# A change to a kernel

A Trainium2 kernel in raw Bass. Each change is traced through the code before it is run; then its result is given, and at the end why.

## The inputs

The reference program's inputs, by name, type and shape:

~~~text
x: float32 [32, 128, 128]
fside_Bx1x1024x16_0: float32 [32, 1, 128, 16]
cond_1024: float32 [32, 128]
L0_cond_W: float32 [128, 128]
L0_cond_fc_bias: float32 [128]
L0_attn_c: float32 [16, 64, 8]
L0_attn_Wq: float32 [128, 128]
L0_attn_bq: float32 [128]
L0_attn_Wk: float32 [128, 128]
L0_attn_bk: float32 [128]
L0_attn_Wv: float32 [128, 128]
L0_attn_bv: float32 [128]
L0_attn_Wo: float32 [128, 128]
L0_attn_bo: float32 [128]
L0_attn_rel_table: float32 [127, 16]
L0_cond2_W: float32 [128, 256]
L0_cond2_b: float32 [128]
L0_cond2_alpha: float32 [128]
L0_ffn_Wg: float32 [8, 128]
L0_ffn_ln_scale: float32 [8, 128]
L0_ffn_ln_bias: float32 [8, 128]
L0_ffn_W1: float32 [8, 128, 32]
L0_ffn_b1: float32 [8, 32]
L0_ffn_W2: float32 [8, 32, 128]
L0_ffn_b2: float32 [8, 128]
L1_cond_Wx: float32 [128, 512]
L1_cond_Wh: float32 [128, 512]
L1_cond_b: float32 [512]
L1_attn_omega: float32 [64, 64]
L1_attn_wq: float32 [1024, 128]
L1_attn_wk: float32 [1024, 128]
L1_attn_wv: float32 [1024, 128]
L1_attn_wo: float32 [128, 1024]
L1_attn_bo: float32 [128]
L1_cond2_Wx: float32 [128, 512]
L1_cond2_Wh: float32 [128, 512]
L1_cond2_b: float32 [512]
L1_ffn_Wr: float32 [128, 16]
L1_ffn_br: float32 [16]
L1_ffn_W1: float32 [16, 128, 128]
L1_ffn_b1: float32 [16, 128]
L1_ffn_g1: float32 [16, 128]
L1_ffn_be1: float32 [16, 128]
L1_ffn_W2: float32 [16, 128, 128]
L1_ffn_b2: float32 [16, 128]
L2_cond_Wx: float32 [128, 512]
L2_cond_Wh: float32 [128, 512]
L2_cond_b: float32 [512]
L2_attn_W_q: float32 [128, 128]
L2_attn_W_dkv: float32 [128, 32]
L2_attn_W_uk: float32 [32, 128]
L2_attn_W_uv: float32 [32, 128]
L2_attn_W_o: float32 [128, 128]
L2_attn_ln_gamma: float32 [32]
L2_attn_ln_beta: float32 [32]
L2_cond2_W_z: float32 [128, 128]
L2_cond2_U_z: float32 [128, 128]
L2_cond2_C_z: float32 [128, 128]
L2_cond2_b_z: float32 [128]
L2_cond2_W_r: float32 [128, 128]
L2_cond2_U_r: float32 [128, 128]
L2_cond2_C_r: float32 [128, 128]
L2_cond2_b_r: float32 [128]
L2_cond2_W: float32 [128, 128]
L2_cond2_U: float32 [128, 128]
L2_cond2_C: float32 [128, 128]
L2_cond2_b: float32 [128]
L2_ffn_ew: float32 [6, 3]
L2_ffn_act_w: float32 [6]
L2_ffn_We: float32 [20, 128, 128]
L2_ffn_be: float32 [20, 128]
L2_ffn_Wq: float32 [6, 128, 128]
L2_ffn_Wk: float32 [6, 128, 128]
L2_ffn_Wv: float32 [6, 128, 128]
L2_ffn_Wo: float32 [6, 128, 128]
L2_ffn_ln_g: float32 [128]
L2_ffn_ln_b: float32 [128]
L3_cond_weight: float32 [128, 128]
L3_attn_Wq: float32 [128, 128]
L3_attn_Wk: float32 [128, 128]
L3_attn_Wv: float32 [128, 128]
L3_attn_Wo: float32 [128, 128]
L3_cond2_router_W: float32 [256, 8]
L3_cond2_router_bias: float32 [8]
L3_cond2_w1: float32 [128, 256]
L3_cond2_w3: float32 [128, 256]
L3_cond2_w2: float32 [256, 128]
L3_cond2_W1e: float32 [8, 128, 128]
L3_cond2_W2e: float32 [8, 128, 128]
L3_ffn_Wp: float32 [128, 128]
L3_ffn_sim_matrix: float32 [8, 128]
L3_ffn_temperature: float32 []
L3_ffn_W1: float32 [8, 128, 512]
L3_ffn_b1: float32 [8, 512]
L3_ffn_W2: float32 [8, 512, 128]
L3_ffn_b2: float32 [8, 128]
~~~

## The kernel

This version passes the check below. Parts that the changes do not touch are left out, as marked.

~~~python
import math
from contextlib import ExitStack, contextmanager
import numpy as np
import concourse.bass as bass
from concourse import mybir
F32 = mybir.dt.float32
ALU = mybir.AluOpType
ACT = mybir.ActivationFunctionType
AX_X = mybir.AxisListType.X
P = 128
NB = 32
NTOK = NB * P
# ... lines 13 to 50 left out
class Core:
    def __init__(self, nc, ctx):
# ... lines 53 to 57 left out
        self.gates = ctx.enter_context(nc.sbuf_tensor("gates", [P, NB * 16], F32))
# ... lines 59 to 63 left out
        self.const = View(self.ctile, "const")
# ... lines 65 to 70 left out
    before = nc.snapshot_sems()
# ... lines 72 to 82 left out
def past(eng, sem, value):
    if not isinstance(value, int) or value > 0:
        eng.wait_ge(sem, value)
def tok(t, n):
    return bass.ds(t, n)
def low_rank_stage(core, dram, rel):
    nc, w, ps = core.nc, core.pack(0), core.ps
    with stage_scope(nc) as ctx:
        sb = lambda name, shape: ctx.enter_context(nc.sbuf_tensor("lr_" + name, shape, F32))
# ... lines 92 to 104 left out
            sp.dma_start(core.ctile[:, :], dram["const"]).then_inc(core.loaded["const"], 16)
# ... lines 106 to 108 left out
        def _(pool):
            pool.memset(core.fill[:, :], 0.0).then_inc(core.filled, 1)
            pool.wait_ge(core.loaded["f"], 16)
            def copy(b, p, first):
                if not first:
                    pool.wait_ge(gram_done, b - 1)
                pool.tensor_copy(factor[:, p, :], core.b[0:16, tok(b * P, P)]).then_inc(factor_ready, 1)
# ... lines 116 to 140 left out
        def _(dve):
# ... lines 142 to 150 left out
            def split_bias(h):
# ... lines 152 to 154 left out
                first, second = left[:, 0, :].unsqueeze(1), left[:, 1, :].unsqueeze(1)
# ... lines 156 to 158 left out
                dve.tensor_tensor(first, whole, parts[0], ALU.subtract).then_inc(split, 1)
                dve.wait_ge(split, done + 2)
                dve.tensor_copy(parts[1], first).then_inc(split, 1)
                dve.wait_ge(split, done + 3)
                dve.tensor_tensor(second, first, parts[1], ALU.subtract).then_inc(split, 1)
# ... lines 164 to 173 left out
        def _(act):
            act.wait_ge(shift_ready, 1)
            with act.Fori(0, NB // 2) as i:
                for p in range(2):
                    b = i * 2 + p
                    act.wait_ge(y_done, b + 1)
                    act.activation(core.a[:, tok(b * P, P)], ps[:, 2 + p, 0:P], ACT.Gelu,
                                   bias=shift[:, tok(b, 1)]).then_inc(gelu_done, 1)
def attention_stage(core, name, steps, unroll, heads, cfg, next_load=None):
    nc, ps, const = core.nc, core.ps, core.const
# ... lines 184 to 194 left out
    with stage_scope(nc) as ctx:
        sb = lambda n, shape: ctx.enter_context(nc.sbuf_tensor(f"{name}_{n}", shape, F32))
# ... lines 197 to 203 left out
        parts, tm, ident16 = [ctx.enter_context(nc.sbuf_tensor(f"{name}_{n}", [P, P], B16))
# ... lines 205 to 249 left out
        def _(pool):
# ... lines 251 to 253 left out
            pool.tensor_copy(pick[:, :, :], const("top_pick").unsqueeze(2).broadcast_to([P, 4, P])).then_inc(
# ... lines 255 to 261 left out
            def split_max(st):
                n = st.n
                tops, rest, none = [tile[:, :].rearrange("p (g t) -> p g t", g=4) for tile in (mt, left, nothing)]
                part = [parts[:, :].rearrange("p (g c) -> p g c", g=4)[:, :, 4 * k:4 * k + 4] for k in range(3)]
# ... lines 266 to 269 left out
                pool.tensor_tensor(part[0], tops, none, ALU.add).then_inc(s["split"], 1)
                pool.wait_ge(s["split"], n * 3 + 1)
                pool.tensor_tensor(rest, tops, part[0], ALU.subtract).then_inc(s["split"], 1)
                pool.wait_ge(s["split"], n * 3 + 2)
                pool.tensor_tensor(part[1], rest, none, ALU.add).then_inc(s["split"], 1)
                pool.wait_ge(s["split"], n * 3 + 3)
                pool.tensor_tensor(part[2], rest, part[1], ALU.subtract).then_inc(s["parts_ready"], 1)
# ... lines 277 to 493 left out
        def _(dve):
# ... lines 495 to 504 left out
            def normalise(st):
# ... lines 506 to 514 left out
                if not two:
                    dve.tensor_tensor(o[:, :].rearrange("p (h g d) -> p h g d", g=2, d=dh), by_tile(turned, 0, dh),
                                      scale.broadcast_to([P, 8, 2, dh]), ALU.mult).then_inc(s["context_ready"], 1)
                else:
                    tiles = turned.rearrange("p (g b r c) -> p g b r c", g=4, b=2, r=2)[:, :, :, :, 0:dh]
                    over = rs[:, :].rearrange("p (g b r) -> p g b r", g=4, b=2).unsqueeze(4)
                    dve.tensor_tensor(o[:, :].rearrange("p (b g r d) -> p g b r d", b=2, g=4, r=2), tiles,
                                      over.broadcast_to([P, 4, 2, 2, dh]), ALU.mult).then_inc(s["context_ready"], 1)
# ... lines 523 to 536 left out
def plain_attention(core, k, rel=None):
    w, const, ps = core.pack(k), core.const, core.ps
    with_bias = rel is not None
    def cfg(nc, ctx, s, name, qt, km, ot):
# ... lines 541 to 553 left out
        def pool(pool, st):
            n, m = st.n, st.m
            past(pool, s["v_done"], n - 1)
            pool.tensor_copy(src[:, m % 2, :], core.a[:, tok(n * P, P)]).then_inc(s["source_ready"], 1)
# ... lines 558 to 573 left out
        def dve_k(dve, st, bank, head_mask):
            n, m = st.n, st.m
            dve.wait_ge(s["qk_done"], n + 1)
            dve.scalar_tensor_tensor(out=km[:, m % 2, :, :], in0=ps[:, bank, P:2 * P].unsqueeze(1).broadcast_to([P, 4, P]),
                                     scalar=bk, in1=head_mask.unsqueeze(2).broadcast_to([P, 4, P]),
                                     op0=ALU.add, op1=ALU.mult).then_inc(s["k_ready"], 1)
        def dve_out(dve, st, bank):
            n, m = st.n, st.m
            xb = core.x[:, tok(n * P, P)]
# ... lines 583 to 586 left out
        if with_bias:
            def bias_turned(pe, out, g):
                for part in range(3):
                    pe.matmul(out, ident16[:, :], rel[:, part, g * BANK:(g + 1) * BANK].rearrange(
                        "p (t j) -> p t j", t=4), start=(part == 0), stop=False, skip_group_check=True)
# ... lines 592 to 601 left out
AHEAD = 4
# ... lines 603 to 618 left out
def in_group(bank, k, gates=1):
    return bank[:, 0:gates * AHEAD * NB].rearrange("p (g t b) -> p g t b", g=gates, t=AHEAD)[:, :, k % AHEAD, :]
# ... lines 621 to 624 left out
class Wave:
    def __init__(self, i, c):
        self.i, self.c = i, c
    def s(self, offset=0):
        return self.i * WAVE_PERIOD + (self.c + offset)
    def every4(self, lag):
# ... lines 631 to 637 stand in the diff
    with eng.Fori(0, (last - first) // WAVE_PERIOD) as i:
        for c in range(first, first + WAVE_PERIOD):
            body(Wave(i, c), False)
    for c in range(last, end):
        body(Wave(0, c), True)
FIRST_LAG, FIRST_KNOWN = 16, 28
def leaky_experts_lstm_stage(core, next_load):
    nc, ps, const = core.nc, core.ps, core.const
    w, v = core.pack(1), core.pack(2)
    NE, NH = 8, 256
    ALL, TURN, OUT = 4, 5, 6
    HIDDEN, ROUTED, UNITS, TURNED, OUTPUT = 4, 5, 7, 9, 10
    NEWTON = 12
    I32, B16 = mybir.dt.int32, mybir.dt.bfloat16
    FILLS = (2, 3, 2, 3)
    with stage_scope(nc) as ctx:
        sb = lambda n, shape, t=F32: ctx.enter_context(nc.sbuf_tensor(f"first_{n}", shape, t))
        sem = lambda n: nc.alloc_semaphore("first_" + n)
        ring = sb("leaky_states", [P, WAVE_PERIOD, NB])
        leak, half_b = sb("leak_twice", [P, 1]), sb("half_bias", [P, 1])
        gl, gz, pre_act = (sb(n, [P, 1, NB]) for n in ("leaky_tanh", "gz", "pre_act"))
        rhs = sb("router_centre_hidden", [P, NE + P + NH])
# ... lines 660 to 662 left out
        lg, hot, g = sb("scores", [P, NE]), sb("hot", [P, NE]), sb("gate", [P, P])
        best, first = sb("best", [P, 1]), sb("first", [P, 1])
        sq = sb("square", [P, P + 1])
        var, half_var, inv, part = (sb(n, [P, 1]) for n in ("variance", "half_variance", "inverse", "part"))
# ... lines 667 to 675 left out
        pick = sb("gate_pick", [96, 4, AHEAD, NB], B16)
        s = {n: sem(n) for n in [
# ... lines 678 to 680 left out
            "hot_ready", "unit_ready", "masked_ready", "turn_done", "gelu_ready", "gt_ready", "out_done", "stored",
            "z_done", "th_ready", "parts", "c_ready", "gate_ready", "tc_ready", "h_ready", "const_ready"]}
        block = ctx.enter_context(nc.Block())
        def tile_at(st, lag, known):
            if (st.c - lag) % 4 or known and not 0 <= (st.c - lag) // 4 < NB:
                return None
            return st.every4(lag)
# ... lines 688 to 691 left out
        def run(eng, body):
            wave_loop(eng, body, FIRST_KNOWN, P - AHEAD, P + FIRST_LAG)
        def ring_tile(st, lag):
            m = (st.c - lag) // 4 % 4
            return ring[:, 4 * m:4 * m + 4, :].rearrange("p t b -> p (t b)")
        def leaky_state(st):
            return const("cond").unsqueeze(1) if st.c == 0 else ring[:, (st.c - 1) % WAVE_PERIOD, :].unsqueeze(1)
# ... lines 699 to 702 left out
        def _(pool):
# ... lines 704 to 706 left out
            def newton(tile):
                at = tile * NEWTON
# ... lines 709 to 711 left out
                for r in range(3):
                    pool.tensor_tensor(part[:, :], inv[:, :], inv[:, :], ALU.mult).then_inc(s["newton"], 1)
                    pool.wait_ge(s["newton"], at + (4 * r + 2))
                    pool.tensor_tensor(part[:, :], part[:, :], half_var[:, :], ALU.mult).then_inc(s["newton"], 1)
                    pool.wait_ge(s["newton"], at + (4 * r + 3))
                    pool.tensor_tensor(part[:, :], part[:, :], newton_const[:, 1:2], ALU.add).then_inc(s["newton"], 1)
                    pool.wait_ge(s["newton"], at + (4 * r + 4))
                    last = pool.tensor_tensor(inv[:, :], inv[:, :], part[:, :], ALU.mult)
# ... lines 720 to 729 left out
        def _(pe):
            wait_pack(pe, core, 1)
            def leaky_pre(quad, base):
                lo = 2 + quad % 2
                pe.matmul(ps[:, lo, 0:AHEAD * NB].rearrange("p (t b) -> p t b", t=AHEAD), w("WzT"),
                          positions(core.x, base, AHEAD), start=True, stop=False, skip_group_check=True)
            def leaky(st):
                past(pe, s["leaky_ready"], st.s())
                lo = st.c % 4 * NB
                pe.matmul(ps[:, 2 + st.c // 4 % 2, lo:lo + NB].unsqueeze(1), w("WhT"), leaky_state(st), start=False,
                          stop=True, skip_group_check=True).then_inc(s["leaky_z_done"], 1)
            def lstm(st):
                past(pe, s["h_ready"], st.s(-FIRST_LAG))
                state = const("cond").unsqueeze(1) if st.c == FIRST_LAG else positions(core.a, st.s(-FIRST_LAG - 1))
# ... lines 744 to 748 left out
            def lstm_pre(st):
                k, bank = st.c % 4, (st.c // 4 + 1) % 2
                if k == 0:
                    pe.wait_ge(s["stored"], st.every4(FIRST_LAG - 4) + 1)
# ... lines 753 to 761 left out
            def hidden(st, tile):
# ... lines 763 to 767 left out
                pe.matmul(ps[:, ALL, 0:NE + P + NH], ring_tile(st, HIDDEN), rhs[:, :], start=True, stop=True).then_inc(
# ... lines 769 to 773 left out
                past(pe, s["gt_ready"], tile)
# ... lines 775 to 777 left out
            def output(tile):
                pe.wait_ge(s["gelu_ready"], tile + 1)
                pe.wait_ge(s["gt_ready"], tile + 1)
                past(pe, s["stored"], tile)
# ... lines 782 to 825 left out
        def _(act):
            act.wait_ge(s["leak_ready"], 2)
            def lstm_tanh(st):
                act.wait_ge(s["z_done"], st.s(1 - FIRST_LAG))
                act.activation(th[:, :, :], ps[:, st.c // 4 % 2, :].rearrange(
                    "p (g t b) -> p g t b", g=4, t=AHEAD)[:, :, st.c % 4, :], ACT.Tanh).then_inc(s["th_ready"], 1)
# ... lines 832 to 842 left out
            def square(tile):
# ... lines 844 to 846 left out
                act.activation(sq[:, 0:P], ps[:, ALL, NE:NE + P], ACT.Square, scale=P ** -0.5).then_inc(
                    s["square_ready"], 1)
                act.activation(lg[:, :], ps[:, ALL, 0:NE], ACT.Copy).then_inc(s["scores_ready"], 1)
            def gelu(tile):
# ... lines 851 to 853 left out
                act.activation(gt[:, :], ps[:, TURN, NH:NH + P], ACT.Copy).then_inc(s["gt_ready"], 1)
# ... lines 855 to 871 left out
        def _(dve):
# ... lines 873 to 883 left out
            def fold(st):
# ... lines 885 to 888 left out
                if st.c == 1:
                    dve.wait_ge(s["shifts_done"], 1)
                    dve.tensor_tensor(b1[:, :], ps[:, TURN, 0:2], w("b1"), ALU.add).then_inc(s["folded"], 1)
                    dve.tensor_copy(rhs[:, 0:NE], w("WgT")).then_inc(s["folded"], 1)
                    dve.tensor_copy(rhs[:, NE:NE + P], const("center")).then_inc(s["folded"], 1)
                if st.c == 2:
                    dve.wait_ge(s["folded"], 11)
                    dve.wait_ge(s["centred_done"], 1)
                    dve.tensor_copy(rhs[:, NE + P:], ps[:, ALL, 0:NH]).then_inc(s["folded"], 1)
# ... lines 898 to 903 left out
            def prepare(st):
                if st.c == 6:
                    for base in (0, 32, 64):
                        dve.tensor_copy(pick[base:base + 4, :, :, :], const("gate_pick", rows=4).rearrange(
                            "p (g b) -> p g b", g=4).unsqueeze(2).broadcast_to([4, 4, AHEAD, NB])).then_inc(
# ... lines 909 to 936 left out
            def state(st):
                dve.wait_ge(s["gate_ready"], st.s(1 - FIRST_LAG))
                dve.wait_ge(s["tc_ready"], st.s(1 - FIRST_LAG))
                dve.tensor_tensor(positions(core.a, st.s(-FIRST_LAG)), tc[:, :].unsqueeze(1), og[:, :].unsqueeze(1),
# ... lines 941 to 961 left out
            def route(tile):
                dve.wait_ge(s["scores_ready"], tile + 1)
                dve.tensor_reduce(best[:, :], lg[:, :], AX_X, ALU.max).then_inc(s["route"], 1)
                dve.wait_ge(s["route"], tile * 3 + 1)
                dve.scalar_tensor_tensor(out=hot[:, :], in0=lg[:, :], scalar=best[:, :], in1=const("tie8"),
                                         op0=ALU.is_equal, op1=ALU.mult).then_inc(s["route"], 1)
                dve.wait_ge(s["route"], tile * 3 + 2)
                dve.tensor_reduce(first[:, :], hot[:, :], AX_X, ALU.max).then_inc(s["route"], 1)
                dve.wait_ge(s["route"], tile * 3 + 3)
                past(dve, s["turn_done"], tile)
                dve.tensor_scalar(g[:, 0:NE], hot[:, :], first[:, :], None, ALU.is_equal).then_inc(s["hot_ready"], 1)
            def units(tile):
                dve.wait_ge(s["inv_ready"], tile + 1)
                past(dve, s["masked_ready"], tile)
                dve.scalar_tensor_tensor(out=u[:, :], in0=ps[:, ALL, NE + P:NE + P + NH], scalar=inv[:, :],
# ... lines 977 to 980 left out
                dve.tensor_tensor(um[:, :].rearrange("p (e h) -> p e h", e=NE),
                                  u[:, :].rearrange("p (e h) -> p e h", e=NE),
                                  g[:, 0:NE].unsqueeze(2).broadcast_to([P, NE, 32]), ALU.mult).then_inc(
                    s["masked_ready"], 1)
            def store(tile):
                dve.wait_ge(s["out_done"], tile + 1)
                xs = positions(core.x, tile * 4, AHEAD)
                dve.tensor_tensor(xs, ps[:, OUT, 0:P].rearrange("p (t b) -> p t b", t=AHEAD), xs, ALU.add).then_inc(
                    s["stored"], 1)
            def body(st, known):
# ... lines 991 to 1006 left out
                tile = tile_at(st, OUTPUT, known)
                if tile is not None:
                    store(tile)
                if known:
                    fold(st)
                    prepare(st)
            run(dve, body)
def lstm_experts_lstm_stage(core, dram):
    nc, ps, const = core.nc, core.ps, core.const
# ... lines 1016 to 1025 stand in the diff
    B16 = mybir.dt.bfloat16
    gates = core.gate(NE)
    with stage_scope(nc) as ctx:
        sb = lambda n, shape, t=F32: ctx.enter_context(nc.sbuf_tensor(f"wave_{n}", shape, t))
        sem = lambda n: nc.alloc_semaphore("wave_" + n)
        th = sb("gates_tanh", [P, 4, HALF])
        og, c2, fc, ic, tc = (sb(n, [P, HALF]) for n in ("output_gate", "c_twice", "fc", "ic", "tc"))
        hb = sb("state_by_batch", [P, P])
        ring = sb("states", [P, 2, WAVE_PERIOD, NB])
        xq = sb("inputs", [P, 2, 2, AHEAD * NB])
# ... lines 1036 to 1038 left out
        pick = sb("group_pick", [96, P], B16)
        w1 = sb("w1_centred", [P, NE * P])
        b1_parts = sb("b1_parts", [P, 3, NE])
        b1_left = sb("b1_left", [P, 2, NE])
        b1_half = sb("b1_half", [P, 3, NE], B16)
        b1_rows = sb("b1_rows", [P, NE * P], B16)
        ones = sb("ones", [P, P], B16)
# ... lines 1046 to 1053 stand in the diff
        newton_const = sb("newton_constants", [P, 2, 4])
        unit = sb("unit", [P, 1])
        u = sb("units", [P, 2, BANK])
        ht = sb("hidden_turned", [P, 2, BANK])
        acc = sb("acc", [P, 2, 4, P])
        two = sb("sum_of_two", [P, 2, P])
        total_in = sb("sum_of_four", [P, 2, P])
        gt = sb("gates_turned", [P, 2, P])
        s = {n: sem(n) for n in [
# ... lines 1063 to 1065 left out
            "logits_done", "lg_ready", "route", "dist_tanh", "gates_ready", "gt_done", "gt_ready",
            "h_done", "square_ready", "summed", "eps_ready", "const_ready", "shift_ready", "guess_ready", "newton",
            "inv_ready", "unit_ready", "turn_done", "gelu_ready", "y_done", "y_added", "two_ready", "sum_ready",
            "total_done", "stored"]}
        block = ctx.enter_context(nc.Block())
        def item(st, lag, known):
            if known and not 0 <= st.c - lag < 4 * NB:
                return None
            return st.s(-lag), st.every4(lag), (st.c - lag) % 4
# ... lines 1075 to 1084 stand in the diff
            return [j for j in range(2) if 0 <= st.c - WAVE_LAG * (1 - j) < P]
        def half_of(tile, name, half):
            return tile(name).rearrange("p (g f) -> p g f", g=4)[:, :, half * HALF:(half + 1) * HALF]
        def quad(st):
            m = st.c // 4 % 4
            return slice(4 * m, 4 * m + 4)
# ... lines 1091 to 1094 left out
        def _(pool):
# ... lines 1096 to 1099 left out
            unit_quad = unit[:, :].unsqueeze(2).broadcast_to([P, AHEAD, NB])
            def input_quad(j, time, parity):
                xs = positions(core.x, time, AHEAD)
                pool.tensor_tensor(xq[:, j, parity, :].rearrange("p (t b) -> p t b", t=AHEAD), xs,
                                   unit_quad, ALU.mult).then_inc(s["x_earlier" if j else "x_later"], 1)
            def inputs(st, known):
# ... lines 1106 to 1108 left out
                if not known or 0 <= st.c + 4 - WAVE_LAG < P:
                    pool.wait_ge(s["stored"], st.every4(WAVE_LAG - 4) + 1)
                    input_quad(0, st.s(4 - WAVE_LAG), (st.c // 4 + 1) % 2)
            def keep(time, m):
                states = ring[:, 0, 4 * m:4 * m + 4, :]
                pool.tensor_tensor(positions(core.a, time, AHEAD), states, unit_quad, ALU.mult).then_inc(s["kept"], 1)
            def source(st, tile):
                m = (st.c - HSRC) // 4 % 4
                pool.wait_ge(s["h_ready"], tile * 4 + 4)
                states = ring[:, 1, 4 * m:4 * m + 4, :]
                pool.tensor_tensor(src[:, m, :].rearrange("p (t b) -> p t b", t=AHEAD), states,
                                   unit_quad, ALU.mult).then_inc(s["source_ready"], 1)
            def tile_gates(tile, m, group):
                pool.wait_ge(s["gates_ready"], group + 1)
                past(pool, s["y_added"], tile * 4 - 4)
                past(pool, s["gt_done"], tile - 1)
                pool.tensor_copy(g[:, m, 0:NE].unsqueeze(1), gates[:, tok(tile, 1), :]).then_inc(s["g_ready"], 1)
            def newton(n, q):
                m, at = q % 2, n * NEWTON
                hv, y, z = half_var[:, m, :], inv[:, m, :], part[:, m, :]
# ... lines 1129 to 1150 left out
            def body(st, known):
                it = item(st, UNIT, known)
                if it is not None:
                    newton(it[0], it[2])
                it = item(st, SUM, known)
                if it is not None and it[2] == 3:
                    tile_sum(it[0], it[1], (st.c - SUM) // 4 % 2)
                if st.c % 4 == 0:
                    inputs(st, known)
                tile = tile_at(st, KEPT, known)
                if tile is not None:
                    pool.wait_ge(s["h_ready"], st.s(-3))
                    keep(st.s(-KEPT), (st.c // 4 - 1) % 4)
                tile = tile_at(st, HSRC, known)
                if tile is not None:
                    past(pool, s["h_done"], tile * 4 - 12)
# ... lines 1167 to 1173 stand in the diff
            keep(P - AHEAD, 3)
        @block.tensor
        def _(pe):
            wait_pack(pe, core, 3)
            def bias(st, known):
                early = known and st.c + 1 < WAVE_LAG
                if known and st.c + 1 in (0, WAVE_LAG):
                    pe.wait_ge(s["halved"], 3 if early else 6)
                    pe.wait_ge(s["bias_ready"], 4 if early else 5)
                pe.matmul(ps[:, (st.c + 1) % 2, :], pick[0:68, :], bias_w[0:68, int(early), :].unsqueeze(
                    1).broadcast_to([68, 2, 4 * HALF]), start=True, stop=False, skip_group_check=True)
# ... lines 1185 to 1189 left out
            def inputs(st, known):
                js = running(st, known)
                if st.c % 4 == 0:
                    if 0 in js:
                        pe.wait_ge(s["x_later"], st.every4(WAVE_LAG) + 1)
# ... lines 1195 to 1200 left out
            def recurrent(st, known):
                past(pe, s["h_ready"], st.s())
                for half in range(2):
                    for j in running(st, known):
                        first = known and st.c == WAVE_LAG * (1 - j)
                        state = const("cond") if first else ring[:, j, (st.c - 1) % WAVE_PERIOD, :]
# ... lines 1207 to 1212 left out
            def fold(st):
# ... lines 1214 to 1219 left out
                if st.c == 4:
                    pe.wait_ge(s["folded"], 1)
                    pe.matmul(ps[:, FOLD_BIAS, 0:NE], const("center"), w("b1"), start=True, stop=True).then_inc(
                        s["fold_done"], 1)
                if st.c == 7:
                    pe.wait_ge(s["split"], 6)
                    pe.wait_ge(s["lg_ready"], 1)
                    pe.wait_ge(s["folded"], NQ + 1)
                    for e in range(NE):
                        last = pe.matmul(ps[0:3, FOLD[e // 4], (e % 4) * P:(e % 4 + 1) * P], b1_parts[:, :, e],
                                         const("ident"), start=True, stop=True)
                    last.then_inc(s["rows_done"], 1)
                if st.c == 16:
                    pe.wait_ge(s["rows_ready"], 2)
            def logits(st, tile):
                m = (st.c - LOGITS) // 4 % 4
                past(pe, s["gt_ready"], tile - 4)
                past(pe, s["stored"], tile - 5)
                if st.c == LOGITS:
                    pe.wait_ge(s["folded"], NQ + 1)
                if st.c == LOGITS + 4:
                    pe.wait_ge(s["rows_ready"], 2)
                pe.matmul(ps[:, SIDE, 0:NE], ring[:, 1, 4 * m:4 * m + 4, :].rearrange("p t b -> p (t b)"), w("Wr"),
                          start=True, stop=True).then_inc(s["logits_done"], 1)
            def gates_turn(st, tile):
                pe.wait_ge(s["g_ready"], tile + 1)
                pe.wait_ge(s["lg_ready"], tile + 5 if not isinstance(tile, int) or tile + 5 < NB else NB)
                past(pe, s["stored"], tile)
                pe.transpose(ps[:, SIDE, 0:P], g[:, (st.c - GTURN) // 4 % 2, :], const("ident")).then_inc(
                    s["gt_done"], 1)
            def total(st, tile):
                m = (st.c - TOTAL) // 4 % 2
                pe.wait_ge(s["sum_ready"], tile + 1)
                pe.wait_ge(s["gt_ready"], tile + 1)
                pe.wait_ge(s["lg_ready"], tile + 6 if not isinstance(tile, int) or tile + 6 < NB else NB)
                pe.matmul(ps[:, SIDE, 0:P], w("b2"), gt[:, m, :], start=True, stop=False)
                pe.matmul(ps[:, SIDE, 0:P], total_in[:, m, :], const("ident"), start=False, stop=True).then_inc(
                    s["total_done"], 1)
            def hidden(st, n, tile, q):
                if q == 0:
                    pe.wait_ge(s["source_ready"], tile + 1)
                past(pe, s["unit_ready"], n - 1)
                bank = HBANK + q % 2
                pe.matmul(ps[:, bank, :], ones[:, :], b1_rows[:, q * CHUNK:(q + 1) * CHUNK], start=True, stop=False,
                          skip_group_check=True)
                pe.matmul(ps[:, bank, :], src[:, (st.c - HID) // 4 % 4, :], w1[:, q * CHUNK:(q + 1) * CHUNK], start=False,
# ... lines 1266 to 1280 left out
            def fill_ends(st):
                if st.c < HID:
                    fill_clock(pe, core, 4, TURN)
                if st.c >= HID + 4 * NB + 2:
                    pe.wait_ge(s["unit_ready"], 4 * NB - 1)
                    fill_clock(pe, core, 4, HBANK)
            def body(st, known):
                recurrent(st, known)
                it = item(st, HID, known)
# ... lines 1290 to 1294 left out
                if later.c < P + WAVE_LAG:
# ... lines 1296 to 1299 left out
                tile = tile_at(st, LOGITS, known)
                if tile is not None:
                    logits(st, tile)
                tile = tile_at(st, GTURN, known)
                if tile is not None:
                    gates_turn(st, tile)
                it = item(st, TURNED, known)
                if it is not None:
                    turn(it[0], it[2])
                tile = tile_at(st, TOTAL, known)
                if tile is not None:
                    total(st, tile)
                it = item(st, OUTPUT, known)
# ... lines 1313 to 1320 left out
        def _(act):
# ... lines 1322 to 1344 left out
            def state(st, known):
                if st.c % 4 == 0:
                    if not known or WAVE_PERIOD <= st.c < P + WAVE_PERIOD:
                        act.wait_ge(s["source_ready"], st.every4(WAVE_PERIOD) + 1)
                    if not known or WAVE_LAG + WAVE_PERIOD <= st.c:
                        act.wait_ge(s["kept"], st.every4(WAVE_LAG + WAVE_PERIOD) + 1)
                act.wait_ge(s["turned_ready"], st.s(1))
                act.activation(ring[:, :, st.c % WAVE_PERIOD, :], ps[:, STATE, 0:2 * NB].rearrange(
                    "p (j b) -> p j b", j=2), ACT.Copy).then_inc(s["h_ready"], 1)
            def gates_kept(st, tile):
                m = (st.c - GTURN) // 4 % 2
                act.wait_ge(s["gt_done"], tile + 1)
                past(act, s["total_done"], tile - 1)
                act.activation(gt[0:NE, m, :], ps[0:NE, SIDE, 0:P], ACT.Copy).then_inc(s["gt_ready"], 1)
            def distance(group):
                act.wait_ge(s["route"], group * ROUTING + 12)
                act.activation(dist[:, :], dist[:, :], ACT.Tanh, scale=0.5).then_inc(s["dist_tanh"], 1)
            def body(st, known):
                gate_tanh(st)
                cell_tanh(st)
                group = group_at(st, 2, known)
                if group is not None:
                    distance(group)
                it = item(st, HID, known)
                if it is not None:
                    square(it[0], it[2])
                tile = tile_at(st, GTURN, known)
                if tile is not None:
                    gates_kept(st, tile)
                turned = item(st, TURNED, known)
# ... lines 1375 to 1381 left out
        def _(dve):
# ... lines 1383 to 1420 left out
            def fold(st):
# ... lines 1422 to 1425 left out
                if st.c == 4:
                    dve.wait_ge(s["fold_done"], NQ + 1)
                    dve.tensor_copy(b1_left[:, 0, :], ps[:, FOLD_BIAS, 0:NE]).then_inc(s["folded"], 1)
# ... lines 1429 to 1431 left out
                    for part_ in range(3):
                        link(dve.tensor_copy(b1_half[:, part_, :], left[part_]))
                        if part_ < 2:
                            link(dve.tensor_tensor(left[part_ + 1], left[part_], b1_half[:, part_, :], ALU.subtract))
# ... lines 1436 to 1443 left out
                if st.c == WAVE_LAG - 1:
# ... lines 1445 to 1460 left out
                dve.wait_ge(s["tc_ready"], st.s(1))
                for half in range(2):
                    rows = slice(half * HALF, (half + 1) * HALF)
                    last = dve.tensor_tensor(hb[rows, rows], tc[rows, :], og[rows, :], ALU.mult)
                last.then_inc(s["batch_ready"], 1)
            def logits(tile):
# ... lines 1467 to 1474 stand in the diff
                if at == 1:
                    routed(dve.tensor_tensor(hot[:, :, :], values, over(top), ALU.is_equal))
                if at == 2:
                    routed(dve.tensor_tensor(hot[:, :, :], hot[:, :, :], tie, ALU.mult))
                if at == 3:
                    routed(dve.tensor_reduce(best[:, :], hot[:, :, :], AX_X, ALU.max))
# ... lines 1481 to 1487 stand in the diff
                done = group * ROUTING + (6 * part_ + at)
# ... lines 1489 to 1498 stand in the diff
                                                        in1=values, op0=ALU.mult, op1=ALU.add))
                if part_ == 1:
                    pick_best(at, work[:, :, :], m2, hot2, routed)
                    if at == 5:
                        past(dve, s["gates_ready"], group)
                        routed(dve.tensor_tensor(dist[:, :], m1[:, :], m2[:, :], ALU.subtract))
                if part_ == 2:
                    if at == 0:
                        routed(dve.tensor_tensor(work[:, :, :], hot1[:, :, :], hot2[:, :, :], ALU.subtract))
                    if at == 1:
                        routed(dve.tensor_tensor(hot1[:, :, :], hot1[:, :, :], hot2[:, :, :], ALU.add))
                    if at == 2:
                        dve.wait_ge(s["dist_tanh"], group + 1)
                        routed(dve.tensor_tensor(work[:, :, :], work[:, :, :], over(dist), ALU.mult))
# ... lines 1513 to 1519 stand in the diff
                past(dve, s["inv_ready"], n - 1)
                dve.tensor_reduce(half_var[:, q % 2, :], sq[:, q % 2, :, :], AX_X, ALU.add).then_inc(s["summed"], 1)
            def guess(n, q):
                dve.wait_ge(s["summed"], n + 1)
                dve.tensor_scalar(shifted[:, q % 2, :], half_var[:, q % 2, :].bitcast(I32), 1, None,
                                  ALU.logical_shift_right).then_inc(s["shift_ready"], 1)
# ... lines 1526 to 1529 left out
            def units(n, q):
                dve.wait_ge(s["inv_ready"], n + 1)
                past(dve, s["turn_done"], n - 1)
                dve.tensor_tensor(u[:, q % 2, :].rearrange("p (e j) -> p e j", e=4),
                                  ps[:, HBANK + q % 2, :].rearrange("p (e j) -> p e j", e=4),
                                  inv[:, q % 2, :].unsqueeze(2).broadcast_to([P, 4, P]), ALU.mult).then_inc(
                    s["unit_ready"], 1)
            def add(st, n, tile, q):
                m = (st.c - OUTPUT) // 4 % 2
# ... lines 1539 to 1552 left out
            def store(tile):
                dve.wait_ge(s["total_done"], tile + 1)
                xs = positions(core.x, tile * 4, AHEAD)
                dve.tensor_tensor(xs, ps[:, SIDE, 0:P].rearrange("p (t b) -> p t b", t=AHEAD), xs, ALU.add).then_inc(
                    s["stored"], 1)
            def body(st, known):
# ... lines 1559 to 1561 left out
                tile = tile_at(st, LOGITS, known)
# ... lines 1563 to 1566 left out
                it = item(st, HID, known)
# ... lines 1568 to 1573 left out
                it = item(st, UNIT, known)
# ... lines 1575 to 1577 left out
                tile = tile_at(st, TOTAL, known)
                if tile is not None:
                    store(tile)
                it = item(st, OUTPUT, known)
# ... lines 1582 to 1587 left out
def gru_stage(core, next_load=None):
    nc, w, ps, const = core.nc, core.pack(5), core.ps, core.const
    with stage_scope(nc) as ctx:
        sb = lambda n, shape: ctx.enter_context(nc.sbuf_tensor(f"gru_{n}", shape, F32))
# ... lines 1592 to 1601 left out
        def state(t):
            return start_state[:, :, :] if isinstance(t, int) and t == 0 else positions(core.a, t - 1)
# ... lines 1604 to 1608 left out
        def _(pe):
# ... lines 1610 to 1615 left out
            def pre(base, parity, which):
                bank, x_w = ((R, "Wr"), (Z, "Wz"), (CAND, "W"))[which]
                out = ps[:, bank + parity, 0:AHEAD * NB].rearrange("p (t b) -> p t b", t=AHEAD)
                pe.matmul(out, const("ident"), shift[:, which:which + 1, :].broadcast_to([P, AHEAD, NB]), start=True,
                          stop=False, skip_group_check=True)
                pe.matmul(out, w(x_w), positions(core.x, base, AHEAD), start=False, stop=False,
                          skip_group_check=True)
            def recurrent(k):
                parity, lo = k // AHEAD % 2, k % AHEAD * NB
# ... lines 1625 to 1689 left out
def norm_stage(core, name, k, src, dst, m, lhs, mean, eps, gamma=None, beta=None, add_to=None, prepare=None):
    nc, ps, const = core.nc, core.ps, core.const
    with stage_scope(nc) as ctx:
        sb = lambda n, shape: ctx.enter_context(nc.sbuf_tensor(f"{name}_{n}", shape, F32))
# ... lines 1694 to 1708 left out
        def _(pe):
# ... lines 1710 to 1712 left out
            def centre(c, p):
                past(pe, s["centred_ready"], c - 1)
                pe.matmul(ps[0:m, p, :], lhs, src[:, tok(c * CHUNK, CHUNK)], start=True, stop=True).then_inc(
# ... lines 1716 to 1781 left out
def pick_first_best(dve, link, values, tie, ne, best, hot, n=NB):
# ... lines 1783 to 1787 left out
def router_stage(core, name, k, src, ne, router, gate_fn, gates, extra=None, act_fn=None, pe_first=None, next_load=None):
    nc, ps = core.nc, core.ps
    with stage_scope(nc) as ctx:
        sb = lambda n, shape: ctx.enter_context(nc.sbuf_tensor(f"{name}_{n}", shape, F32))
# ... lines 1792 to 1826 left out
def expert_stage(core, name, k, ne, gates, hidden, out_rhs, depth, rows_of, b2=None, shared=None, finish=None,
                 next_load=None, setup=None, n_hidden=None):
    nc, ps, const = core.nc, core.ps, core.const
    nj = n_hidden
    slots = 2 * max(depth, 1) if depth > 1 else 3
    with stage_scope(nc) as ctx:
        sb = lambda n, shape: ctx.enter_context(nc.sbuf_tensor(f"{name}_{n}", shape, F32))
# ... lines 1834 to 1838 left out
        s = {n: sem(n) for n in ["g_ready", "gt_done", "gt_ready", "init_done", "h_done", "h_ready", "y_done",
# ... lines 1840 to 1852 left out
        def _(pool):
            def one(c):
                past(pool, s["y_added"], c * ne)
                pool.tensor_copy(g[:, :, :], gates[:, bass.ds(c * 4, 4), :]).then_inc(s["g_ready"], 1)
# ... lines 1857 to 1860 left out
        def _(pe):
# ... lines 1862 to 1867 left out
            def one(c):
                if "pe_first" in hidden:
                    hidden["pe_first"](pe, c, bufs)
                if b2 is not None:
# ... lines 1872 to 1876 left out
                    pe.wait_ge(s["gt_ready"], c + 1)
# ... lines 1878 to 1906 left out
        def _(act):
            wait_pack(act, core, k)
            users = [max([e for e in range(ne) if first_tile(e) <= j < first_tile(e) + depth]) for j in range(nj)]
            def one(c):
                if "act_first" in hidden:
                    hidden["act_first"](act, c, bufs)
                if b2 is not None:
                    act.wait_ge(s["gt_done"], c + 1)
                    past(act, s["init_done"], c)
                    act.activation(gt[:, :, :], ps[0:ne, 4, :].rearrange("p (t j) -> p t j", t=4),
                                   ACT.Copy).then_inc(s["gt_ready"], 1)
# ... lines 1918 to 1927 left out
        def _(dve):
            wait_pack(dve, core, k)
            def one(c):
# ... lines 1931 to 1946 left out
                finish(dve, c, ps[:, 4, :]).then_inc(s["stored"], 1)
# ... lines 1948 to 1958 left out
def layer3_gates(core):
    w = core.pack(7)
    def extra(sb, sem):
        b = dict(lg=sb("scores", [P, NB, 8]), best=sb("best", [P, NB]), work=sb("work", [P, NB, 8]),
                 hot=sb("hot", [P, NB, 8]), hot2=sb("hot2", [P, NB, 8]), low=sb("low", [P, NB]),
                 cond_ready=sem("cond_ready"), second=w("rT"))
        def pool(pool):
            pool.tensor_copy(core.b[:, :].rearrange("p (b t) -> p b t", t=P),
                             core.const("cond").unsqueeze(2).broadcast_to([P, NB, P])).then_inc(b["cond_ready"], 1)
# ... lines 1968 to 1975 left out
    def gate_fn(dve, link, logits, gates, logits_done, act_done, dve_ready, b, sb):
        lg, best, work, hot, hot2, low = (b[n] for n in ("lg", "best", "work", "hot", "hot2", "low"))
# ... lines 1978 to 2035 left out
def cosine_gates(core):
    w, ps, const = core.pack(7), core.ps, core.const
# ... lines 2038 to 2059 left out
    def act_fn(act, ps_, logits_done, act_done, dve_ready, b):
# ... lines 2061 to 2071 left out
        act.activation(b["work"][:, :, :], b["work"][:, :, :], ACT.Exp).then_inc(act_done, 1)
    def gate_fn(dve, link, logits, gates, logits_done, act_done, dve_ready, b, sb):
        lg, best, work, hot, hot2 = (b[n] for n in ("lg", "best", "work", "hot", "hot2"))
# ... lines 2075 to 2099 left out
        dve.tensor_tensor(work[:, :, :], lg[:, :, :], bc(best), ALU.subtract).then_inc(dve_ready, 1)
# ... lines 2101 to 2113 left out
def linear_attention_stage(core, next_load=None):
    nc, w, ps, const = core.nc, core.pack(2), core.ps, core.const
# ... lines 2116 to 2121 left out
    with stage_scope(nc) as ctx:
        sb = lambda n, shape: ctx.enter_context(nc.sbuf_tensor(f"lin_{n}", shape, F32))
# ... lines 2124 to 2160 left out
        def _(pool):
            def body(p):
                st = p[0]
                if st is not None and st.m == 0:
                    past(pool, s["v_done"], st.n - NP)
                    pool.tensor_copy(src[:, slot(st), :], core.a[:, tok(st.u * P, P)]).then_inc(s["source_ready"], 1)
# ... lines 2167 to 2275 left out
        def _(dve):
# ... lines 2277 to 2294 left out
            def normalise(st):
# ... lines 2296 to 2305 left out
                dve.tensor_tensor(o[:, st.m % 2, :, :].rearrange("p a (h d) -> p (a h) d", h=2), total[:, :, 0:DH],
                                  inv[:, :].unsqueeze(2).broadcast_to([P, HEADS, DH]), ALU.mult).then_inc(
# ... lines 2308 to 2326 left out
    nc, w, ps, const = core.nc, core.pack(4), core.ps, core.const
# ... lines 2328 to 2338 left out
def latent_attention(core):
    w, const, ps = core.pack(4), core.const, core.ps
    def cfg(nc, ctx, s, name, qt, km, ot):
        sb = lambda n, shape: ctx.enter_context(nc.sbuf_tensor(f"{name}_{n}", shape, F32))
# ... lines 2343 to 2361 left out
        def pool(pool, st):
            n, m = st.n, st.m
            past(pool, s["v_done"], n - 1)
            pool.tensor_copy(src[:, m % 2, :], core.a[:, tok(n * P, P)]).then_inc(s["source_ready"], 1)
            pool.tensor_copy(lat[:, m % 2, :], core.b[0:32, tok(n * P, P)]).then_inc(s["source_ready"], 1)
# ... lines 2367 to 2377 left out
        def dve_k(dve, st, bank, head_mask):
            n, p = st.n, st.m % 2
            both = lambda lo: ps[:, bank, lo:lo + 2 * P].rearrange("p (t j) -> p t j", t=2)
            over = lambda c: const(c).unsqueeze(1).broadcast_to([P, 2, P])
# ... lines 2382 to 2384 left out
            dve.tensor_tensor(even[:, :, :], both(0), over("cos"), ALU.mult).then_inc(rotated, 1)
            dve.tensor_tensor(odd[:, :, :], both(2 * P), over("sin"), ALU.mult).then_inc(rotated, 1)
# ... lines 2387 to 2390 left out
            dve.tensor_tensor(km[:, p, :, :], key[:, :].unsqueeze(1).broadcast_to([P, 4, P]),
                              head_mask.unsqueeze(2).broadcast_to([P, 4, P]), ALU.mult).then_inc(s["k_ready"], 1)
# ... lines 2393 to 2430 left out
def cell_attention(core, comp, comp_bias, edge, edge_bias, turn):
    w, const, ps = core.pack(5), core.const, core.ps
    def cfg(nc, ctx, s, name, qt, km, ot):
# ... lines 2434 to 2445 left out
        def pool(pool, st):
            if st.m < PAIRS:
                past(pool, s["qk_done"], st.n - (2 * PAIRS - 1))
                pool.tensor_copy(node(st.m, 0), core.a[:, tok(st.u * (2 * P * PAIRS) + st.m * (2 * P), 2 * P)]).then_inc(
# ... lines 2450 to 2492 left out
        sb = lambda n, shape: ctx.enter_context(nc.sbuf_tensor("cellw_" + n, shape, F32))
# ... lines 2494 to 2501 left out
    nc, w, ps, const = core.nc, core.pack(6), core.ps, core.const
    with stage_scope(nc) as ctx:
        sb = lambda n, shape: ctx.enter_context(nc.sbuf_tensor(f"mod_{n}", shape, F32))
# ... lines 2505 to 2574 left out
def program(nc, dram, out):
    with ExitStack() as ctx:
# ... lines 2577 to 2594 left out
        with ExitStack() as end:
            stored = end.enter_context(nc.semaphore("stored"))
            block = end.enter_context(nc.Block())
            @block.sync
            def _(sp):
                sp.dma_start(out, core.x[:, :]).then_inc(stored, 16)
                sp.wait_ge(stored, 16)
def host_layout(i):
    f = np.float32
    part = np.arange(P)
# ... lines 2605 to 2628 left out
    c["tie16"] = np.tile(np.arange(16, 0, -1).astype(f), (P, 1))
# ... lines 2630 to 2706 left out
~~~

## The check

Each version is built for the chip and then run in the instruction-level simulator with its race detector on. The run must end, and the outputs must be finite and agree with the reference within bounds. A version can fail by a data race, a semaphore race, a deadlock, NaN or inf, wrong values, a read of memory that it has not written, or a refusal by the build. The simulator fills memory that was never written with NaN and refuses most reads of bytes that still belong to an earlier tile. The race detector takes semaphore waits and drains, with what follows from them, as order. Queue order serves between TensorE's matmuls and transposes, except in the row-tile case below; on another engine it does not order a compute instruction's write after an earlier compute instruction's read, whatever the distance. It also counts as data races, when nothing orders them, two engines on one PSUM bank and 32-partition quadrant, reads included; two matmuls from different row tiles of one tiling mode into one bank and quadrant; and two Pool instructions in which different Q7 cores both read or both write the same 16 partitions, the cores being counted from each operand's start partition. A wait on an engine's compute instruction covers its earlier compute instructions. Most reads of SBUF or PSUM bytes last written under another tensor's name are refused, padding included.

## Change 1, to the kernel above

~~~diff
--- before.py
+++ after.py
@@ -631,7 +631,7 @@
         return self.i * (WAVE_PERIOD // 4) + (self.c - lag) // 4
     def group(self, lag):
         return self.i + (self.c - lag) // WAVE_PERIOD
-WAVE_PERIOD, WAVE_LAG, WAVE_FIRST, WAVE_LAST = 16, 32, 44, P - AHEAD
+WAVE_PERIOD, WAVE_LAG, WAVE_FIRST, WAVE_LAST = 16, 24, 44, P - AHEAD
 def wave_loop(eng, body, first=WAVE_FIRST, last=WAVE_LAST, end=P + WAVE_LAG):
     for c in range(first):
         body(Wave(0, c), True)
@@ -1016,10 +1016,10 @@
     packs = [core.pack(4), core.pack(3)]
     w = core.pack(3)
     NE, NQ = 16, 4
-    HID, UNIT, TURNED, OUTPUT, SUM, TOTAL, LOGITS, GTURN, ROUTE = 18, 19, 20, 21, 22, 26, 5, 24, 18
+    HID, UNIT, TURNED, OUTPUT, SUM, TOTAL, LOGITS, GTURN, ROUTE = 10, 11, 12, 13, 14, 18, 5, 16, 10
     STATE, SIDE, HBANK, TURN, OUT = 2, 3, 4, 6, 7
-    HSRC, GSRC, KEPT = 14, 20, WAVE_LAG + AHEAD + 3
-    NEWTON, ROUTING = 11, 16
+    HSRC, GSRC, KEPT = 6, 12, WAVE_LAG + AHEAD + 3
+    NEWTON, ROUTING, PAIR = 11, 16, 2 * AHEAD
     FOLD, FOLD_BIAS = (3, 7, 4, 5), 3
     HALF = P // 2
     I32 = mybir.dt.int32
@@ -1046,8 +1046,8 @@
         src = sb("src", [P, 4, P])
         g = sb("gate", [P, 2, P])
         lg = sb("logits", [P, NB, NE])
-        m1, m2, best, dist = (sb(n, [P, 4]) for n in ("first", "second", "best", "distance"))
-        hot1, hot2, work = (sb(n, [P, 4, NE]) for n in ("hot1", "hot2", "work"))
+        m1, m2, best, dist = (sb(n, [P, 2]) for n in ("first", "second", "best", "distance"))
+        hot1, hot2, work = (sb(n, [P, 2, NE]) for n in ("hot1", "hot2", "work"))
         sq = sb("square", [P, 2, 4, P + 1])
         half_var, inv, part = (sb(n, [P, 2, 4]) for n in ("half_variance", "inverse", "part"))
         shifted = sb("variance_shifted", [P, 2, 4], I32)
@@ -1075,10 +1075,12 @@
         def tile_at(st, lag, known):
             it = item(st, lag, known)
             return it[1] if it is not None and it[2] == 0 else None
+        def pair_of(st, lag):
+            return st.i * (WAVE_PERIOD // PAIR) + (st.c - lag) // PAIR
         def group_at(st, part, known):
             if known and not ROUTE <= st.c - part < ROUTE + P:
                 return None
-            return st.group(ROUTE) if (st.c - ROUTE) % WAVE_PERIOD == part else None
+            return pair_of(st, ROUTE) if (st.c - ROUTE) % PAIR == part else None
         def running(st, known):
             if not known:
                 return [0, 1]
@@ -1167,7 +1169,7 @@
                     source(st, tile)
                 tile = tile_at(st, GSRC, known)
                 if tile is not None:
-                    tile_gates(tile, (st.c - GSRC) // 4 % 2, st.group(GSRC))
+                    tile_gates(tile, (st.c - GSRC) // 4 % 2, pair_of(st, GSRC))
             input_quad(1, 0, 0)
             wave_loop(pool, body)
             pool.wait_ge(s["h_ready"], P + WAVE_LAG)
@@ -1467,8 +1469,8 @@
                 dve.wait_ge(s["logits_done"], tile + 1)
                 dve.tensor_tensor(lg[:, tok(tile, 1), :], ps[:, SIDE, 0:NE].unsqueeze(1), w("br").unsqueeze(1),
                                   ALU.add).then_inc(s["lg_ready"], 1)
-            over = lambda t: t[:, :].unsqueeze(2).broadcast_to([P, 4, NE])
-            tie = const("tie16").unsqueeze(1).broadcast_to([P, 4, NE])
+            over = lambda t: t[:, :].unsqueeze(2).broadcast_to([P, 2, NE])
+            tie = const("tie16").unsqueeze(1).broadcast_to([P, 2, NE])
             def pick_best(at, values, top, hot, routed):
                 if at == 0:
                     routed(dve.tensor_reduce(top[:, :], values, AX_X, ALU.max))
@@ -1481,7 +1483,7 @@
                 if at == 4:
                     routed(dve.tensor_tensor(hot[:, :, :], hot[:, :, :], over(best), ALU.is_equal))
             def route(st, known, at):
-                part_ = (st.c - ROUTE) % WAVE_PERIOD
+                part_ = (st.c - ROUTE) % PAIR
                 group = group_at(st, part_, known) if part_ < 3 else None
                 if group is None or (part_, at) == (2, 5):
                     return
@@ -1489,10 +1491,10 @@
                 if part_ or at:
                     dve.wait_ge(s["route"], done)
                 routed = lambda ins: ins.then_inc(s["route"], 1)
-                values = lg[:, tok(group * 4, 4), :]
+                values = lg[:, tok(group * 2, 2), :]
                 if part_ == 0:
                     if at == 0:
-                        dve.wait_ge(s["lg_ready"], group * 4 + 4)
+                        dve.wait_ge(s["lg_ready"], group * 2 + 2)
                     pick_best(at, values, m1, hot1, routed)
                     if at == 5:
                         routed(dve.scalar_tensor_tensor(out=work[:, :, :], in0=hot1[:, :, :], scalar=-1.0e30,
@@ -1513,7 +1515,7 @@
                     if at == 3:
                         routed(dve.tensor_tensor(hot1[:, :, :], hot1[:, :, :], work[:, :, :], ALU.add))
                     if at == 4:
-                        dve.tensor_scalar(gates[:, tok(group * 4, 4), :], hot1[:, :, :], 0.5, None,
+                        dve.tensor_scalar(gates[:, tok(group * 2, 2), :], hot1[:, :, :], 0.5, None,
                                           ALU.mult).then_inc(s["gates_ready"], 1)
             def sums(n, q):
                 dve.wait_ge(s["square_ready"], n + 1)
~~~

### Trace

Step 1. The hunks in order.
- `WAVE_LAG` goes from 32 to 24. It feeds `end=P + WAVE_LAG` (now 152), `running`, the `stored`/`kept` waits and ring timing.
- Stage clocks: HID 18→10, UNIT 11, TURNED 12, OUTPUT 13, SUM 14, TOTAL 26→18, GTURN 24→16, ROUTE 18→10, HSRC 14→6, GSRC 20→12. LOGITS stays at 5. `KEPT` becomes 31. `PAIR = 8` is new.
- `m1, m2, best, dist` become [P,2], and `hot1, hot2, work` become [P,2,16].
- `pair_of` is added, and `group_at` uses it with `PAIR`.
- `tile_gates` gets `pair_of(st, GSRC)`, which feeds the `gates_ready` wait.
- `over` and `tie` broadcast to [P,2,NE].
- `part_` is taken modulo `PAIR`; `values` and the `gates` slice cover two tiles; the `lg_ready` wait becomes `group * 2 + 2`.

Step 2. Shapes and space. `values = lg[:, tok(group * 2, 2), :]` is [P,2,16], matching `hot1`, `work`, `over(...)` and `tie`. The last pair, 15, covers tiles 30 and 31, inside NB = 32. The buffers shrink, so space cannot become a problem.

Step 3. Does routing have its logits in time? Pair 0 starts at clock 10 and waits `lg_ready` 2. Tile 1's logits are issued at clock 5+4 = 9. Pair 1 starts at 18, and tile 3's logits are issued at 17. A middle trip, i=0 and c=50: `pair_of` gives (50-10)//8 = 5, needing `lg_ready` 12; tile 11's logits are at 5+44 = 49. Pair 15 at c=130 needs tile 31, issued at 129. The dependency precedes its use each time.

Step 4. Does Pool pick the right pair? `tile_gates` runs at clocks 12, 16, 20 for tiles 0, 1, 2, with pairs 0, 0, 1. `gates_ready` 1 comes from part 2 at clock 12, and 2 at clock 20. In the loop `pair_of` adds 2 per `i`, which matches 16 clocks over 8. `group * ROUTING` still has 16 increments per group: 6+6+4, with the final `gates` write counted on `gates_ready` instead. The indices hold.

Step 5. Do the hidden units read `b1_rows` before it is filled, since HID=10 now precedes the `if st.c == 16:` wait in `fold`? `logits` has `if st.c == LOGITS + 4: pe.wait_ge(s["rows_ready"], 2)` at clock 9, and `if st.c == LOGITS: pe.wait_ge(s["folded"], NQ + 1)` at clock 5. Both precede clock 10 on the same engine. The FOLD banks 4 and 5, reused as HBANK, are behind the same `rows_ready` wait, so far as the printed lines show.

Step 6. Does the later layer get its input? At clock c, Pool waits `stored` at `st.every4(WAVE_LAG - 4) + 1`; at c=20 that is tile 0, `stored` 1. TOTAL for tile 0 is at clock 18. The old pair of figures was 28 against 26, the same two-clock margin.

Step 7. `gates_turn` is unchanged, but GTURN moved by 8 while LOGITS did not. Its lines are `pe.wait_ge(s["g_ready"], tile + 1)` and `pe.wait_ge(s["lg_ready"], tile + 5 if not isinstance(tile, int) or tile + 5 < NB else NB)`. With tile 0 it runs in the known part at c=16: `tile_at` gives item 0, tile 0. The wait is `lg_ready >= 5`.

Who raises `lg_ready`? DVE `logits(tile)`, once per tile, after `dve.wait_ge(s["logits_done"], tile + 1)`. `logits_done` is raised by PE `logits(st, tile)` at clocks 5+4·tile: tile 0 at 5, 1 at 9, 2 at 13, 3 at 17, 4 at 21. When PE reaches clock 16 it has issued three logits matmuls, so `lg_ready` can reach only 3.

Could the remaining logits be issued before that wait? The PE body at clock 16 calls `logits` only if (16-5)%4 == 0; 11%4 is 3, so nothing is added. Tile 4's matmul is at clock 21, on the same PE stream, behind the wait. The Trainium skill's overview gives each engine its own instruction stream and program counter, and its tensor page allows only LDWEIGHTS to be pulled ahead, with MATMULs in program order. The wait blocks the very instruction that would satisfy it.

In the old version, GTURN=24 against tile 4 at clock 21 gave three clocks of slack. So `+5` was derived from the old spacing and is now five clocks too early.

Step 8. Can any unseen line raise `lg_ready` more? The printed increment in the DVE `logits` is one per tile, indexed `tile + 1` by routing (`group * 2 + 2`), so an additional increment would break that accounting. The count stands at 3 against 5.

Step 9. `total` has the same fault: at clock 18+4t it waits `lg_ready` tile+6, needing logits of tile+5 at 25+4t. With tile 0 that is clock 25 against 18. It would block as well, had PE got past clock 16.

Step 10. The ring slots at the tail. The `keep` in the body uses `(st.c // 4 - 1) % 4`: at c=31, time 0, later-layer clocks 24..27 sit in slots 8..11, and (7-1)%4 = 2 agrees. After the loop, `keep(P - AHEAD, 3)` copies slots 12..15. Times 124..127 are now produced at clocks 148..151, slots 4..7, quad 1. With lag 32 they were at 156..159, slots 12..15. So the final four positions of `core.a` would be stale states from clocks 140..143: a wrong-value fault, reached only at the end of the stage.

Step 11. Ranking. The PE block at clock 16 holds on every schedule and comes long before the tail `keep`. Races in omitted lines of the first 16 clocks cannot be excluded, yet the printed waits cover the early reads examined. The forecast is a deadlock: PE waiting on `lg_ready >= 5`, DVE waiting on `logits_done` that PE has not issued, and Pool and ScalarE stalling behind them.

Verdict before the run: it deadlocks (chance of passing: 2 in 100).

### Result

The version deadlocked.

~~~text
DeadlockException: Deadlock detected!
simulate(): machine quiescent with 10 timeline(s) still parked — deadlock:
  Core 0: PE waits for DVE, DVE waits for PE.
  The program has branches, so an instruction said to be still to come may never run.
  Core 0: PE is stuck at I-9519 (Matmult, kernel.py:1250): wave_lg_ready (Sem136) is 3 and must be >= 5. DVE I-13308 (TensorTensor, kernel.py:1470) would add 1, but comes 10 instructions after I-13295, where DVE is stuck; 12 more instructions would add to it.
  Core 0: DVE is stuck at I-13295 (EventSemaphore, just before kernel.py:1552): wave_y_done (Sem154) is 3 and must be >= 4. PE I-9531 (Matmult, kernel.py:1273) would add 1, but comes 10 instructions after I-9519, where PE is stuck; 60 more instructions would add to it.
  Core 0: ACT is stuck at I-11634 (Activation, kernel.py:1360): wave_gt_done (Sem140) is 0 and must be >= 1. PE I-9519 (Matmult, kernel.py:1250) would add 1, but PE is stuck at it; 15 more instructions would add to it.
  Core 0: PL is stuck at I-6949 (TensorTensor, kernel.py:1148): wave_y_added (Sem155) is 3 and must be >= 4. DVE I-13299 (TensorScalarPtr, kernel.py:1552) woul
~~~

## Trying a fix

Step 7 found it: PE's I-9519 is `gates_turn` for tile 0, `wave_lg_ready` 3 against 5. Counts become `tile + 3` there, `tile + 4` in `total` (step 9), slot 1 in the final `keep` (step 10). Equally, `logits` must wait for `tile - 2` and `tile - 3`.

~~~diff
--- before.py
+++ after.py
@@ -1174,5 +1174,5 @@
             wave_loop(pool, body)
             pool.wait_ge(s["h_ready"], P + WAVE_LAG)
-            keep(P - AHEAD, 3)
+            keep(P - AHEAD, (WAVE_LAG // 4 - 1) % 4)
         @block.tensor
         def _(pe):
@@ -1236,6 +1236,6 @@
             def logits(st, tile):
                 m = (st.c - LOGITS) // 4 % 4
-                past(pe, s["gt_ready"], tile - 4)
-                past(pe, s["stored"], tile - 5)
+                past(pe, s["gt_ready"], tile - 2)
+                past(pe, s["stored"], tile - 3)
                 if st.c == LOGITS:
                     pe.wait_ge(s["folded"], NQ + 1)
@@ -1246,5 +1246,5 @@
             def gates_turn(st, tile):
                 pe.wait_ge(s["g_ready"], tile + 1)
-                pe.wait_ge(s["lg_ready"], tile + 5 if not isinstance(tile, int) or tile + 5 < NB else NB)
+                pe.wait_ge(s["lg_ready"], tile + 3 if not isinstance(tile, int) or tile + 3 < NB else NB)
                 past(pe, s["stored"], tile)
                 pe.transpose(ps[:, SIDE, 0:P], g[:, (st.c - GTURN) // 4 % 2, :], const("ident")).then_inc(
@@ -1254,5 +1254,5 @@
                 pe.wait_ge(s["sum_ready"], tile + 1)
                 pe.wait_ge(s["gt_ready"], tile + 1)
-                pe.wait_ge(s["lg_ready"], tile + 6 if not isinstance(tile, int) or tile + 6 < NB else NB)
+                pe.wait_ge(s["lg_ready"], tile + 4 if not isinstance(tile, int) or tile + 4 < NB else NB)
                 pe.matmul(ps[:, SIDE, 0:P], w("b2"), gt[:, m, :], start=True, stop=False)
                 pe.matmul(ps[:, SIDE, 0:P], total_in[:, m, :], const("ident"), start=False, stop=True).then_inc(
~~~

Tile t turns at 16+4t, after logits of t+2 at 13+4t; `total` at 18+4t follows t+3 at 17+4t. Logits of tile k, at 5+4k, follow the turn of k-3 and the total of k-4, so the stronger waits can be met and guard the `SIDE` bank. The last `keep` reads slots 4 to 7. The remaining risk is a schedule constant in a left-out line; a pass is likely. Chance of passing: 85 in 100.

The patched version passed the check.

The run confirms that the four waits' new counts and the new quad of the last `keep`, taken together, let the stage end with right values; the patched version was not run on a chip. The patch cures the fault and keeps the shorter lag and the pairs. "`logits` must wait" is not shown: no run tested that hunk or the last `keep` alone, and PE's `h_ready` wait ahead of `logits` likely gives that order already, which rests on left-out lines.

## Why change 1 failed

The rule, that a wait must not need an increment that can come, directly or through another engine, only after an instruction behind that wait on its own engine, follows from the code and the message. Before the change `GTURN` at 24 came after tile 4's logits at 21, and `TOTAL` at 26 after tile 5's at 25. A chip would hang too: the Trainium skill's debugging page lists unsatisfiable semaphore waits as a cause of hangs.

The trace in hindsight. Step 7 decided it. Step 11 is false in "DVE waiting on `logits_done` that PE has not issued": the message has DVE at `y_done`, 3 against 4, because the fourth output, at clock 16, comes after `gates_turn` in PE's body. The stalls of Pool and ScalarE are confirmed. Step 9's second wait is lowered in the patched version, from 6 to 4 for tile 0. Step 10's tail fault was never reached in the failing run; the patched version has it mended, with (24 // 4 - 1) % 4 = 1, the quad named there, which the try calls slot 1. The trace did not examine `past(pe, s["gt_ready"], tile - 4)`: tile 3's logits at clock 17 follow tile 0's transpose into SIDE at 16, and there `tile - 4` is negative, so this line no longer waits for the reader. The patched version waits `tile - 2`. Whether the order was really lost was not run: at clock 17 `recurrent` already waits `h_ready` 17, which ACT's `state` raises at clock 16, likely after `gates_kept`, though its call is among the left-out lines. Step 5 rested partly on left-out lines.

To carry over. When pipeline stage offsets are shifted, recompute every semaphore offset between two stages whose distance changed, counting which increments the waiting engine has itself enabled by that clock; also recompute ring slots written as constants after the loop.
